# A change to a kernel

A Trainium2 kernel in raw Bass for eight cores. Each change is traced through the code before it is run; then its result is given, and at the end why.

## The inputs

The reference program's inputs, by name, type and shape, before any split over the cores:

~~~text
x: float32 [32, 256, 256]
cond_1024: float32 [32, 256]
L0_cond_router_w: float32 [8, 256]
L0_cond_router_t_w: float32 [8, 256]
L0_cond_router_bias: float32 [8]
L0_cond_sw1: float32 [512, 256]
L0_cond_sw3: float32 [512, 256]
L0_cond_sw2: float32 [256, 512]
L0_cond_rw1: float32 [8, 128, 256]
L0_cond_rw2: float32 [8, 256, 128]
L1_cond_Wx: float32 [256, 256]
L1_cond_Wh: float32 [256, 256]
L1_cond_b: float32 [256]
~~~

## The kernel

This version passes the check below. Parts that the changes do not touch are left out, as marked.

~~~python
# ... lines 1 to 3 stand in the diff
F32 = mybir.dt.float32
F32R = mybir.dt.float32r
F16 = mybir.dt.float16
ALU = mybir.AluOpType
ACT = mybir.ActivationFunctionType
AX = mybir.AxisListType
P = 128
CORES = 8
BATCH, TIME, DIM = 32, 256, 256
SEQS = BATCH // CORES
EXPERTS = 8
HIDDEN_SHARED = 512
KT = DIM // P
STEPS = 64
CHUNKS = TIME // STEPS
TOK = STEPS * SEQS
SHARED = HIDDEN_SHARED // P
BLOCKS = SHARED + EXPERTS
TILES = 2 * SHARED + EXPERTS
EPS = 1e-9
Z_SCALE = 2.0 ** 8
COND = 0
RW = COND + KT * SEQS
RT = RW + KT * EXPERTS
RB = RT + KT * EXPERTS
RANK = RB + EXPERTS
EYE = RANK + EXPERTS
WH = EYE + P
# ... lines 32 to 40 stand in the diff
UNIT_COLS = KT * P
UNIT_MMS = 6
CHUNK_MMS = len(UNITS) * UNIT_MMS
LOADS = [u.split() for u in ("T0", "T1", "T2 T3", "T4 T5", "T6 T7", "T8 T9", "D0 D1", "T10 T11", "D2 D3", "T12 T13",
                             "T14 T15", "D4 D5", "D6 D7", "D8 D9", "D10 D11")]
# ... lines 46 to 49 left out
for _piece in LOADS:
    _ends.append(_ends[-1] + len(_piece) * UNIT_COLS)
PIECES = list(zip(_ends, _ends[1:])) + [(WX, W_COLS)]
X_AFTER = (5, 7, 11)
def place(unit):
    return PLACES.index(unit) * UNIT_COLS
FIRST_SPLITS = [(place(f"T{i}"), place(f"T{i}") + 2 * UNIT_COLS) for i in (4, 6, 8, 10, 12, 14, 0, 2)]
LATER_SPLITS = ([(place(f"D{b}"), place(f"D{b}") + UNIT_COLS) for b in range(BLOCKS)]
                + [(WX + k * DIM, WX + (k + 1) * DIM) for k in range(KT)])
# ... lines 59 to 64 stand in the diff
TURN_STEP = 1
LOW_ROW = 32
BIAS_MMS = KT
INPUT_MMS = BIAS_MMS * 3 * KT
INPUT_LAG = 3
AHEAD, BEHIND = 2, 4
WARM_UPS = 9
def plan():
    blocks = [[], [-2] * AHEAD + [-1] * BEHIND] + [[] for _ in range(2, CHUNKS)]
    inputs = [[] for _ in range(CHUNKS)]
# ... lines 75 to 81 stand in the diff
                inputs[n] += [t] * INPUT_RATE
                free -= INPUT_RATE
        for _ in range(free):
            if len(blocks[c]) == CHUNK_MMS and c + 1 < CHUNKS:
                c += 1
            (blocks[c] if len(blocks[c]) < CHUNK_MMS else idle).append(t)
    assert all(inputs[n][-1] <= n * STEPS - 3 for n in range(1, CHUNKS))
    return blocks, inputs, idle
RATE, INPUT_RATE = 3, 2
MORE_STEPS = 8
BLOCK_STEPS, INPUT_STEPS, IDLE_STEPS = plan()
def work_tables(c):
    pe, act, dve = {}, {}, {}
    tile_step = {}
    for mm, t in enumerate(BLOCK_STEPS[c]):
        unit, n = UNITS[mm // UNIT_MMS], mm % UNIT_MMS
        pe.setdefault(t, []).append((unit[0], int(unit[1:]), n))
        if unit[0] == "T" and n == UNIT_MMS - 1:
            tile_step[int(unit[1:])] = t
    made = []
    for b in range(BLOCKS):
# ... lines 103 to 114 stand in the diff
        act.setdefault(split, []).append(("high", b))
        dve.setdefault(split + 1, []).append(("low", b))
    last = BLOCK_STEPS[c][-1]
    for k in range(KT):
        dve.setdefault(last + 1 + k, []).append(("residual", k))
        act.setdefault(last + 2 + k, []).append(("high_x1", k))
        dve.setdefault(last + 3 + k, []).append(("low_x1", k))
    for n, t in enumerate(INPUT_STEPS[c]):
        pe.setdefault(t, []).append(("I", n, 0))
# ... lines 124 to 130 stand in the diff
    t = 0
    for what, by in wants:
        while (any(t in ACT_WORK[c] for c in range(CHUNKS)) or any(t + 1 in DVE_WORK[c] for c in range(CHUNKS))
               or (t + 1) % GROUP == ADD_SLOT):
            t += 1
        assert t + 2 <= by, (what, t, by)
# ... lines 137 to 166 stand in the diff
            return ctx.enter_context(nc.sbuf_tensor(name, shape, dt))
        def pb(name, shape):
            return ctx.enter_context(nc.psum_tensor(name, shape, F32))
        def sem(name):
            return ctx.enter_context(nc.semaphore(name))
        probe = sb("probe", [P, 1])
        w_raw = sb("w_raw", [P, W_COLS])
        w_hi = sb("w_hi", [P, W_COLS], F32R)
        w_lo = sb("w_lo", [P, W_COLS], F32R)
        small = sb("small", [P, S_COLS])
        x = sb("x", [P, CHUNKS, KT, TOK])
        x_hi = sb("x_hi", [P, CHUNKS, KT, TOK], F32R)
        x_lo = sb("x_lo", [P, CHUNKS, KT, TOK], F32R)
        x1 = [sb(f"x1_{p}", [P, KT, TOK]) for p in range(2)]
        x1_hi = sb("x1_hi", [P, KT, TOK], F32R)
        x1_lo = sb("x1_lo", [P, KT, TOK], F32R)
        gate_bc = [sb(f"gate_bc{p}", [P, TOK // P, EXPERTS, P]) for p in range(2)]
        g = [sb(f"g{i}", [P, TOK]) for i in range(BLOCKS)]
        hs_first = sb("hs_first", [P, BLOCKS, TOK])
        u = [sb(f"u{i}", [P, TOK]) for i in range(2)]
        hs = [sb(f"hs{i}", [P, TOK]) for i in range(4)]
        hs_hi = [sb(f"hs_hi{i}", [P, TOK], F32R) for i in range(6)]
        hs_lo = [sb(f"hs_lo{i}", [P, TOK], F32R) for i in range(6)]
        cond_t = sb("cond_t", [P, KT, P])
        cond_s = sb("cond_s", [P, KT * SEQS])
        wh_hi = sb("wh_hi", [P, KT * DIM], F16)
        wh_lo = sb("wh_lo", [P, KT * DIM], F16)
        state_parts = [sb(f"state_parts{i}", [P, KT, 2 * SEQS], F16) for i in range(4)]
        b_raw = sb("b_raw", [LOW_ROW + 1, DIM])
# ... lines 196 to 202 stand in the diff
        gate_twice = sb("gate_twice", [P, TOK // P, LOW_ROW + EXPERTS])
        gate_parts = sb("gate_parts", [LOW_ROW + EXPERTS, TOK], F32R)
        pick = sb("pick", [LOW_ROW + EXPERTS, EXPERTS], F32R)
        rec = [pb(f"rec{p}", [P, 512]) for p in range(2)]
# ... lines 207 to 214 stand in the diff
                  for n in range(2)]
        probe_set = sem("probe_set")
        small_loaded = sem("small_loaded")
        wh_loaded = sem("wh_loaded")
        b_loaded = sem("b_loaded")
        x_loaded = [sem(f"x_loaded{c}") for c in range(CHUNKS)]
        w_loaded = [sem(f"w_loaded{i}") for i in range(len(PIECES))]
        comb_stored = sem("comb_stored")
# ... lines 223 to 228 left out
        gate_loaded = [sem(f"gate_loaded{c}") for c in range(CHUNKS)]
# ... lines 230 to 232 left out
        wx_scaled = sem("wx_scaled")
        x_hi_done = sem("x_hi_done")
        x_lo_done = sem("x_lo_done")
        t_bias_done = sem("t_bias_done")
# ... lines 237 to 249 stand in the diff
        block_done = sem("block_done")
        x1_done = sem("x1_done")
        x1_hi_done = sem("x1_hi_done")
        x1_lo_done = sem("x1_lo_done")
# ... lines 254 to 263 left out
        z_done = sem("z_done")
        h_hi_done = sem("h_hi_done")
        h_done = sem("h_done")
# ... lines 267 to 269 left out
        def z(t, m=None, steps=1):
            bank, at = rec[(t // STEPS) % 2], (t % STEPS) * SEQS
            if m is not None:
                return bank[:, m * TOK + at:m * TOK + at + steps * SEQS]
            return bank[:, 0:KT * TOK].rearrange("p (m n) -> p m n", m=KT)[:, :, at:at + SEQS]
        def state(t, steps=1):
            at = (t % GROUP) * SEQS
            return h[(t // GROUP) % 2][:, :, at:at + steps * SEQS]
        def high_part(t):
            return state_parts[(t - 1) % 4][:, :, SEQS:2 * SEQS]
        def low_part(t):
            return state_parts[t % 4][:, :, 0:SEQS]
        def up_bank(c, tile):
            return up[(c * TILES + tile) % UP_BANKS][:, 0:TOK]
        def piece_of(col):
            return next(i for i, (a, b) in enumerate(PIECES) if a <= col < b)
        def splits_to(col):
            return next(i for i, (a, b) in enumerate(SPLITS) if a <= col < b) + 1
# ... lines 288 to 290 left out
        def _(sp):
            def load_x(c):
                sp.dma_start(x[:, c], x_in[c]).then_inc(x_loaded[c], 16)
            def load_w(n):
                a, b = PIECES[n]
                sp.dma_start(w_raw[:, a:b], w_in[a * P:b * P].rearrange("(p n) -> p n", p=P)).then_inc(w_loaded[n], 16)
            load_x(0)
            for n in range(len(PIECES)):
                load_w(n)
                for c, after in enumerate(X_AFTER):
                    if n == after:
                        load_x(c + 1)
            sp.dma_start(small[:, WH:], s_in[:, WH:]).then_inc(wh_loaded, 16)
# ... lines 304 to 321 stand in the diff
                    sp.wait_ge(hs_done, (c + 1) * BLOCKS)
                    gates_in(c + 2)
                sp.wait_ge(out_done, (c + 1) * GROUPS)
                for k in range(KT):
                    store(c, k, slice(0, TOK))
            late = TOK - GROUP * SEQS
            sp.wait_ge(out_done, CHUNKS * GROUPS - 1)
            for k in range(KT):
                store(CHUNKS - 1, k, slice(0, late))
            sp.wait_ge(out_done, CHUNKS * GROUPS)
            store(CHUNKS - 1, slice(0, KT), slice(late, TOK))
            sp.wait_ge(out_stored, 16 * (KT * CHUNKS + 1))
        @block.tensor
        def _(pe):
            def mm(dst, w, v, start=False, stop=False):
                return pe.matmul(dst, w, v, start=start, stop=stop, skip_group_check=True)
            def time_bias():
                pe.wait_ge(cond_tiled, 1)
                for k in range(KT):
                    ins = mm(bias_bank[:, 0:EXPERTS], cond_t[:, k, :],
                             small[:, RT + k * EXPERTS:RT + (k + 1) * EXPERTS], k == 0, k == KT - 1)
                ins.then_inc(t_bias_done, 1)
            def logits(c):
                if c == 0:
                    pe.wait_ge(small_loaded, 16)
# ... lines 347 to 359 stand in the diff
                    pe.wait_ge(t_bias_copied, 1)
                    for n in range(TILES_OF):
# ... lines 362 to 370 stand in the diff
                if n == 0:
                    pe.wait_ge(picks_made, 2)
                    pe.wait_ge(gate_lo_done, 1)
                if n == 3:
                    pe.wait_ge(hs_done, SHARED + 2)
                for e in (2 * n, 2 * n + 1):
                    rows = pick[:, e:e + 1].broadcast_to([LOW_ROW + EXPERTS, P])
                    ins = mm(spread[e], rows, gate_parts[:, :], e % 2 == 0, True)
# ... lines 379 to 382 left out
                pe.wait_ge(w_lo_done, splits_to(col))
            def up_wait(c, i):
                back, prev = divmod(c * TILES + i - UP_BANKS, TILES)
                if c == 1 and i == 1:
# ... lines 387 to 397 stand in the diff
                pe.wait_ge(w_loaded[piece_of(col)], 16)
                if i == 0:
                    pe.wait_ge(x_loaded[0], 16)
                for k in range(KT):
                    ins = mm(up_bank(0, i), w_raw[:, col + k * P:col + (k + 1) * P], x[:, 0, k, :], k == 0, k == KT - 1)
                ins.then_inc(up_done, 1)
            def up_mm(c, i, n):
                part, k = divmod(n, KT)
# ... lines 406 to 420 left out
                ins = mm(up_bank(c, i), w[:, col:col + P], v[:, c, k, :], n == 0, n == UNIT_MMS - 1)
                if n == UNIT_MMS - 1:
                    ins.then_inc(up_done, 1)
            def down_whole(b, halves):
                pe.wait_ge(hs_done, b + 1)
                col = place(f"D{b}")
                pe.wait_ge(w_loaded[piece_of(col)], 16)
                for m in halves:
                    ins = mm(first_sums[m], w_raw[:, col + m * P:col + (m + 1) * P], hs_first[:, b, :],
                             b == 0, b == BLOCKS - 1)
                    if m == 0 and b == BLOCKS - 1:
# ... lines 432 to 434 left out
            def down_mm(c, b, n):
                part, m = divmod(n, KT)
                col = place(f"D{b}") + m * P
                if n == 0:
                    pe.wait_ge(hs_hi_done, (c - 1) * BLOCKS + b + 1)
# ... lines 440 to 445 left out
                if part == 2 and m == 0:
                    pe.wait_ge(hs_lo_done, (c - 1) * BLOCKS + b + 1)
                w = w_lo if part == 1 else w_hi
                v = hs_lo[b % 6] if part == 2 else hs_hi[b % 6]
                ins = mm(acc[:, m, :], w[:, col:col + P], v[:, :], b == 0 and n == 0, b == BLOCKS - 1 and part == 2)
# ... lines 451 to 456 stand in the diff
                    pe.wait_ge(hs_done, BLOCKS)
                mm(rec[c % 2][:, m * TOK:(m + 1) * TOK], b_parts[:, m * P:(m + 1) * P], ones[:, :], m == 0)
            def input_whole(k):
                if k == 0:
                    pe.wait_ge(wx_scaled, 1)
                pe.wait_ge(x1_done, k + 1)
                for m in range(KT):
                    col = WX + k * DIM + m * P
                    ins = mm(rec[0][:, m * TOK:(m + 1) * TOK], w_raw[:, col:col + P], x1[0][:, k, :])
                if k == KT - 1:
                    ins.then_inc(input_done, 1)
            def input_mm(c, n):
# ... lines 469 to 478 left out
                ins = mm(rec[c % 2][:, m * TOK:(m + 1) * TOK], w[:, col:col + P], v[:, k, :])
                if n == INPUT_MMS - 1:
                    ins.then_inc(input_done, 1)
            def moe(c, t):
                for what, i, n in PE_WORK[c].get(t, ()):
                    if what == "T":
                        up_mm(c, i, n)
                    if what == "D":
# ... lines 487 to 491 left out
            def wh(part, k, m):
                return part[:, k * DIM + m * P:k * DIM + (m + 1) * P]
            def start_state():
                pe.wait_ge(wh_loaded, 16)
                pe.wait_ge(cond_scaled, 1)
                for m in range(KT):
                    for k in range(KT):
                        mm(z(0, m), small[:, WH + k * DIM + m * P:WH + k * DIM + (m + 1) * P],
                           cond_s[:, k * SEQS:(k + 1) * SEQS])
            def weights_low(t):
# ... lines 502 to 505 left out
                for m in range(KT):
                    for k in range(KT):
                        mm(z(t + 1, m), wh(wh_lo, k, m), high_part(t)[:, k, :])
            def weights_high(t):
                pe.wait_ge(h_lo_done, t + 1)
                if (t + 2) % STEPS:
                    for m in range(KT):
                        for k in range(KT):
                            ins = mm(z(t + 1, m, 2), wh(wh_hi, k, m), state_parts[t % 4][:, k, :])
                else:
                    for m in range(KT):
                        for k in range(KT):
                            ins = mm(z(t + 1, m), wh(wh_hi, k, m), low_part(t)[:, k, :])
# ... lines 519 to 521 left out
            def first_high(t):
                for m in range(KT):
                    for k in range(KT):
                        ins = mm(z(t + 1, m), wh(wh_hi, k, m), high_part(t)[:, k, :])
                ins.then_inc(first_high_done, 1)
            pe.wait_ge(ones_set, 1)
            for _ in range(WARM_UPS):
                mm(acc[:, :, :], ones[:, 0:P],
                   ones[:, :].rearrange("p (o n) -> p o n", o=1).broadcast_to([P, KT, TOK]), True)
            for what, n in map(parted, FIRST_PE):
                if what == "time_bias":
                    time_bias()
                if what == "logits":
                    logits(n)
                if what == "turn_gates":
                    turn_gates(n)
# ... lines 538 to 541 left out
                elif what == "T":
                    for mm_ in range(UNIT_MMS):
                        up_mm(0, n, mm_)
                if what == "D":
# ... lines 546 to 560 left out
            first_high(0)
            moe(1, -1)
            for t in range(TIME - 1):
                weights_low(t)
# ... lines 565 to 572 stand in the diff
        def _(act):
            def split(n):
                a, b = SPLITS[n]
                if a < WX:
# ... lines 577 to 581 left out
            def scale_wx():
                act.wait_ge(w_loaded[len(PIECES) - 1], 16)
                act.activation(w_raw[:, WX:W_COLS], w_raw[:, WX:W_COLS], ACT.Copy, scale=Z_SCALE
                               ).then_inc(wx_scaled, 1)
            def split_wh():
                act.wait_ge(wh_loaded, 16)
                act.activation(wh_hi[:, :], small[:, WH:WH + KT * DIM], ACT.Copy, scale=Z_SCALE).then_inc(wh_hi_done, 1)
            def split_x(c):
                act.wait_ge(x_loaded[c], 16)
                act.copy(x_hi[:, c], x[:, c]).then_inc(x_hi_done, 1)
            def part_x(n):
                c, k = FIRST_X + n // KT, n % KT
                act.wait_ge(x_loaded[c], 16)
                act.copy(x_hi[:, c, k], x[:, c, k]).then_inc(x_hi_done, 1)
            def split_bias():
                act.wait_ge(b_cleared, 2)
                act.wait_ge(b_loaded, 32)
                act.activation(b_parts[0:LOW_ROW + 1, :], b_raw[:, :], ACT.Copy, scale=Z_SCALE).then_inc(b_hi_done, 1)
            def scores(i):
                a, b = ROUTE_TILES[i]
                act.wait_ge(router_step[i], LOGIT_OPS)
                act.activation(per_token["score"][:, a:b, :], per_token["logit"][:, a:b, :], ACT.Sigmoid
                               ).then_inc(score_done, 1)
            def squash(c, b):
                tile = 2 * b if b < SHARED else b + SHARED
                act.wait_ge(up_done, c * TILES + tile + 1)
                if c > 0:
                    act.wait_ge(hs_done, (c - 1) * BLOCKS + b + 1)
# ... lines 610 to 616 stand in the diff
                if (c - 1) * BLOCKS + b >= 6:
                    act.wait_ge(block_done, c * BLOCKS + b - 5)
                act.copy(hs_hi[b % 6][:, :], hs[b % 4][:, :]).then_inc(hs_hi_done, 1)
            def high_x1(c, k):
# ... lines 621 to 623 left out
                act.copy(x1_hi[:, k, :], x1[c % 2][:, k, :]).then_inc(x1_hi_done, 1)
# ... lines 625 to 632 left out
            def later(t):
                what, n = ACT_LATER.get(t, ("", 0))
                if what == "split":
                    split(n)
                if what == "part_x":
                    part_x(n)
            def state_high(t):
                if t == 1 or t % STEPS == 0 and t > 0:
                    act.wait_ge(first_high_done, t // STEPS + 1)
                act.activation(high_part(t), z(t), ACT.Tanh, scale=1.0 / Z_SCALE).then_inc(h_hi_done, 1)
            def state_full(t):
                if t > 0:
                    act.wait_ge(z_done, t)
                act.activation(state(t), z(t), ACT.Tanh, scale=1.0 / Z_SCALE).then_inc(h_done, 1)
            act.dma_start(small[:, 0:WH], s_in[:, 0:WH]).then_inc(small_loaded, 16)
            act.wait_ge(probe_set, 1)
            act.activation(probe[:, :], probe[:, :], ACT.Sigmoid)
            for what, n in map(parted, FIRST_ACT):
                if what == "x":
                    split_x(n)
                if what == "split":
                    split(n)
                if what == "wx":
                    scale_wx()
                if what == "wh":
                    split_wh()
                if what == "bias":
# ... lines 660 to 667 stand in the diff
            state_high(0)
            state_full(0)
            state_high(1)
            moe(1, -1)
            for t in range(TIME - 1):
                state_full(t + 1)
                if t + 2 < TIME - 1:
                    state_high(t + 2)
# ... lines 676 to 681 stand in the diff
            pool.memset(ones[:, :].bitcast(F32), 1.0).then_inc(ones_set, 1)
            pool.memset(b_parts[:, :].bitcast(F32), 0.0).then_inc(b_cleared, 1)
            pool.memset(b_raw[:, :], 0.0).then_inc(b_cleared, 1)
            pool.memset(pick[:, :].bitcast(F32), 0.0).then_inc(picks_cleared, 1)
            pool.memset(gate_twice[:, :, :], 0.0).then_inc(gate_twice_cleared, 1)
            pool.wait_ge(small_loaded, 16)
            pool.tensor_copy(cond_t[:, :, :].rearrange("p k (t b) -> p k t b", b=SEQS),
                             small[:, COND:COND + KT * SEQS].rearrange("p (k o b) -> p k o b", k=KT, o=1)
                             .broadcast_to([P, KT, P // SEQS, SEQS])).then_inc(cond_tiled, 1)
        @block.vector
        def _(dve):
# ... lines 693 to 702 left out
            def low_wh():
                dve.wait_ge(wh_hi_done, 1)
                dve.scalar_tensor_tensor(out=wh_lo[:, :], in0=small[:, WH:WH + KT * DIM], scalar=Z_SCALE,
                                         in1=wh_hi[:, :], op0=ALU.mult, op1=ALU.subtract).then_inc(wh_lo_done, 1)
# ... lines 707 to 709 left out
            def each(v):
                p, n = v.shape
                return v.rearrange("p (t o) -> p t o", o=1).broadcast_to([p, n, EXPERTS])
            def per_expert(v, tiles):
                return v.rearrange("p (o e) -> p o e", o=1).broadcast_to([P, tiles, EXPERTS])
            def routing(i, op):
                a, b = ROUTE_TILES[i]
                n, done = b - a, router_step[i]
                logit, score, sel, hit, mask1, mask, comb = (
                    per_token[k][:, a:b, :] for k in ("logit", "score", "sel", "hit", "first", "mask", "comb"))
                top, den = (per_tile[k][:, a:b] for k in ("top", "den"))
# ... lines 721 to 727 stand in the diff
                else:
                    dve.wait_ge(done, op)
                if op == 0:
                    raw = turned[i][:, 0:n * EXPERTS].rearrange("p (t e) -> p t e", t=n)
                    ins = dve.tensor_tensor(logit, raw, t_bias_all, ALU.add)
                elif op == 1:
                    ins = dve.tensor_tensor(sel, score, bias, ALU.add)
# ... lines 735 to 738 left out
                elif op in (4, 10):
                    ins = dve.tensor_tensor(hit, hit, rank, ALU.mult)
# ... lines 741 to 744 left out
                elif op == 7:
                    ins = dve.scalar_tensor_tensor(out=sel, in0=mask1, scalar=-3.0e38, in1=sel, op0=ALU.mult,
                                                   op1=ALU.add)
                elif op == 13:
                    ins = dve.tensor_tensor(mask, mask1, mask, ALU.add)
                elif op == 14:
                    ins = dve.tensor_tensor(comb, mask, score, ALU.mult)
                elif op == 15:
                    ins = dve.tensor_reduce(den, comb, AX.X, ALU.add)
                elif op == 16:
                    ins = dve.scalar_tensor_tensor(out=mask, in0=each(den), scalar=EPS, in1=mask, op0=ALU.is_le,
                                                   op1=ALU.mult)
                elif op == 17:
                    ins = dve.tensor_scalar(den, den, EPS, None, ALU.add)
                elif op == 18:
                    ins = dve.reciprocal(den, den)
                elif op == 19:
                    ins = dve.tensor_tensor(comb, comb, each(den), ALU.mult)
                else:
                    out = comb
                    if i == 0:
# ... lines 766 to 768 left out
                        out = gate_twice[:, :, col:col + EXPERTS]
                    ins = dve.scalar_tensor_tensor(out=out, in0=mask, scalar=0.5, in1=comb, op0=ALU.mult, op1=ALU.max)
                ins.then_inc(done, 1)
            def split_gates():
                dve.wait_ge(comb_turned[0], 1)
                dve.tensor_copy(gate_parts[:, :], first_gates[0:LOW_ROW + EXPERTS, 0:TOK]).then_inc(gate_hi_done, 1)
                dve.wait_ge(gate_hi_done, 1)
# ... lines 776 to 784 stand in the diff
                for row in (0, LOW_ROW):
                    rows = slice(row, row + EXPERTS)
                    dve.tensor_copy(pick[rows, :], small[rows, EYE + row:EYE + row + EXPERTS]).then_inc(picks_made, 1)
            def scale_condition():
                dve.wait_ge(small_loaded, 16)
                dve.tensor_scalar(cond_s[:, :], small[:, COND:COND + KT * SEQS], Z_SCALE, None, ALU.mult
                                  ).then_inc(cond_scaled, 1)
            def copy_time_bias():
                dve.wait_ge(t_bias_done, 1)
                dve.tensor_copy(t_bias[:, :], bias_bank[:, 0:EXPERTS]).then_inc(t_bias_copied, 1)
            def low_bias():
                dve.wait_ge(b_hi_done, 1)
                rows = slice(LOW_ROW, LOW_ROW + 1)
# ... lines 798 to 815 stand in the diff
                else:
                    e = b - SHARED
                    if c == 0:
# ... lines 819 to 828 stand in the diff
                    dve.wait_ge(block_done, c * BLOCKS + b - 5)
                dve.tensor_tensor(hs_lo[b % 6][:, :], hs[b % 4][:, :], hs_hi[b % 6][:, :].bitcast(F32), ALU.subtract
                                  ).then_inc(hs_lo_done, 1)
            def residual(c, m):
                if c == 0 and m == 0:
                    dve.wait_ge(left_done, 1)
                elif c == 0 or m == 0:
                    dve.wait_ge(block_done, (c + 1) * BLOCKS)
                    if c >= 2:
                        dve.wait_ge(out_stored, 16 * KT * (c - 1))
                dve.scalar_tensor_tensor(out=x1[c % 2][:, m, :], in0=first_sums[m] if c == 0 else acc[:, m, :],
                                         scalar=1.0 / 3.0, in1=x[:, c, m, :],
                                         op0=ALU.mult, op1=ALU.add).then_inc(x1_done, 1)
            def low_x1(c, k):
                dve.wait_ge(x1_hi_done, (c - 1) * KT + k + 1)
                if c > 1:
                    dve.wait_ge(input_done, c)
                dve.tensor_tensor(x1_lo[:, k, :], x1[c % 2][:, k, :], x1_hi[:, k, :].bitcast(F32), ALU.subtract
# ... lines 847 to 854 stand in the diff
                        low(c, b)
                    if what == "residual":
                        residual(c, b)
                    if what == "low_x1":
                        low_x1(c, b)
            def later(t):
                what, n = DVE_LATER.get(t, ("", 0))
                if what == "split":
# ... lines 863 to 865 left out
            def add_states(n):
                dve.wait_ge(h_done, (n + 1) * GROUP)
                c, at = n // GROUPS, n % GROUPS * GROUP * SEQS
                tokens = x1[c % 2][:, :, at:at + GROUP * SEQS]
                dve.tensor_tensor(tokens, state(n * GROUP, GROUP), tokens, ALU.add).then_inc(out_done, 1)
# ... lines 871 to 873 left out
            for what, n in map(parted, FIRST_DVE):
                if what == "pick":
                    make_picks()
                if what == "cond":
                    scale_condition()
                if what == "time_bias":
                    copy_time_bias()
                if what == "bias":
                    low_bias()
                if what == "wh":
                    low_wh()
                if what == "low_x":
                    low_x(n)
                if what == "low":
                    low_split(n)
                if what in ("first_route", "later_route"):
# ... lines 890 to 899 stand in the diff
                    residual(0, n)
            state_low(0)
            for t in range(TIME - 1):
                if t + 1 < TIME - 1:
                    state_low(t + 1)
# ... lines 905 to 912 stand in the diff
def kernel(x, cond_1024, L0_cond_router_w, L0_cond_router_t_w, L0_cond_router_bias, L0_cond_sw1,
           L0_cond_sw3, L0_cond_sw2, L0_cond_rw1, L0_cond_rw2, L1_cond_Wx, L1_cond_Wh, L1_cond_b):
    import numpy as np
    import concourse.bacc as bacc
    from concourse.bass_utils import run_bass_kernel_spmd
# ... lines 918 to 922 left out
    x_np = np.asarray(x).reshape(CORES, SEQS, CHUNKS, STEPS, KT, P).transpose(0, 2, 5, 4, 3, 1)
    x_np = np.ascontiguousarray(x_np).reshape(CORES, CHUNKS, P, KT, TOK)
    w1, w3, wx = cols(L0_cond_sw1), cols(L0_cond_sw3), rows(L1_cond_Wx)
    sw2, rw1, rw2 = np.asarray(L0_cond_sw2), np.asarray(L0_cond_rw1), np.asarray(L0_cond_rw2)
    def unit(name):
        i = int(name[1:])
        if name[0] == "T" and i < 2 * SHARED:
            return (w3 if i % 2 else w1).reshape(P, KT, SHARED, P)[:, :, i // 2].reshape(P, UNIT_COLS)
        if name[0] == "T":
            return rw1[i - 2 * SHARED].reshape(P, KT, P).transpose(2, 1, 0).reshape(P, UNIT_COLS)
        if i < SHARED:
            return sw2[:, i * P:(i + 1) * P].T
        return rw2[i - SHARED].T
    w_np = np.concatenate([np.concatenate([unit(name) for name in piece], axis=1).reshape(-1) for piece in LOADS]
                          + [wx.reshape(-1)])
    bias = np.broadcast_to(np.asarray(L0_cond_router_bias)[None, :], (P, EXPERTS))
    rank = np.broadcast_to(np.arange(EXPERTS, 0, -1, dtype=np.float32)[None, :], (P, EXPERTS))
# ... lines 940 to 942 left out
    for n in range(CORES):
        cond = np.asarray(cond_1024)[n * SEQS:(n + 1) * SEQS]
        s_np = np.concatenate([cols(cond), cols(L0_cond_router_w), cols(L0_cond_router_t_w), bias, rank, eye,
                               rows(L1_cond_Wh)], axis=1)
        maps.append({"x_in": x_np[n], "w_in": w_np, "s_in": np.ascontiguousarray(s_np), "b_in": b_np})
    nc = bacc.Bacc("TRN2", target_bir_lowering=False, num_devices=CORES)
    ins = [nc.dram_tensor(n, a.shape, F32, kind="ExternalInput").ap() for n, a in maps[0].items()]
    scratch = nc.dram_tensor("scratch", (LATER_TILES * EXPERTS, P), F32, kind="Internal").ap()
    out = nc.dram_tensor("out", (P, CHUNKS, KT, TOK), F32, kind="ExternalOutput").ap()
    moe_rnn(nc, *ins, scratch, out)
    results = run_bass_kernel_spmd(nc, maps, core_ids=list(range(CORES))).results
    got = np.stack([np.asarray(r["out"]) for r in results])
    got = got.reshape(CORES, P, CHUNKS, KT, STEPS, SEQS).transpose(0, 5, 2, 4, 3, 1)
    return np.ascontiguousarray(got).reshape(BATCH, TIME, DIM)
~~~

## The check

Each version is built for the chip and then run in the instruction-level simulator with its race detector on. The run must end, and the outputs must be finite and agree with the reference within bounds. A version can fail by a data race, a semaphore race, a deadlock, NaN or inf, wrong values, a read of memory that it has not written, or a refusal by the build. The simulator fills memory that was never written with NaN and refuses most reads of bytes that still belong to an earlier tile.

## Change 1, to the kernel above

~~~diff
--- before.py
+++ after.py
@@ -1,3 +1,4 @@
+import math
 from contextlib import ExitStack
 import concourse.bass as bass
 from concourse import mybir
@@ -32,9 +33,11 @@
 S_COLS = WH + KT * DIM
 TILES_OF = TOK // P
 ALL_TILES = CHUNKS * TILES_OF
-ROUTE_TILES = [(0, TILES_OF), (TILES_OF, ALL_TILES)]
+ROUTE_TILES = [(0, TILES_OF), (TILES_OF, 2 * TILES_OF), (2 * TILES_OF, ALL_TILES)]
+PASSES = len(ROUTE_TILES)
 LATER_TILES = ALL_TILES - TILES_OF
-LOGIT_OPS, ROUTER_OPS = 1, [22, 21]
+LOGIT_OPS, ROUTER_OPS = 1, [22, 21, 21]
+LOGIT_STEPS = range(3, 35, 4)
 UP_BANKS = 3
 UNITS = ("T0 T1 T2 T3 T4 T5 D0 T6 T7 D1 T8 D2 T9 D3 T10 T11 D4 T12 D5 T13 D6 T14 D7 T15 "
          "D8 D9 D10 D11").split()
@@ -59,6 +62,7 @@
 SPLITS = FIRST_SPLITS + LATER_SPLITS
 FIRST_X = 2
 WHOLE_T = 4
+EARLY_D = 6
 GROUP = 16
 GROUPS = STEPS // GROUP
 ADD_SLOT = 3
@@ -75,7 +79,7 @@
     idle = []
     c = 1
     for t in range(TIME - 1):
-        free = RATE + (t < MORE_STEPS)
+        free = RATE + (t < MORE_STEPS) - (t in LOGIT_STEPS)
         for n in range(1, CHUNKS):
             whole, lagged = len(blocks[n]) == CHUNK_MMS, blocks[n] and blocks[n][-1] + INPUT_LAG <= t
             if whole and len(inputs[n]) < (BIAS_MMS + INPUT_MMS if lagged else BIAS_MMS):
@@ -103,12 +107,13 @@
         if b < SHARED:
             gate, value = tile_step[2 * b], tile_step[2 * b + 1]
             act.setdefault(gate + 1, []).append(("squash", b))
-            dve.setdefault(gate + 2, []).append(("half_silu", b))
+            dve.setdefault(gate + 2, []).append(("half", b))
             made.append(max(gate + 3, value + 1))
         else:
             tile = tile_step[b + SHARED]
             act.setdefault(tile + 1, []).append(("squash", b))
-            made.append(tile + 2)
+            dve.setdefault(tile + 2, []).append(("half", b))
+            made.append(tile + 3)
         dve.setdefault(made[b], []).append(("product", b))
     for b in range(BLOCKS):
         split = made[b] + (2 if made[b] + 1 in act else 1)
@@ -124,7 +129,8 @@
     return pe, act, dve
 PE_WORK, ACT_WORK, DVE_WORK = zip(*([{}] * 3 if c == 0 else work_tables(c) for c in range(CHUNKS)))
 def later_tables():
-    wants = [(("split", len(FIRST_SPLITS) + b), BLOCK_STEPS[1][UNITS.index(f"D{b}") * UNIT_MMS]) for b in range(BLOCKS)]
+    wants = [(("split", len(FIRST_SPLITS) + b), BLOCK_STEPS[1][UNITS.index(f"D{b}") * UNIT_MMS])
+             for b in range(EARLY_D, BLOCKS)]
     wants += [(("split", len(FIRST_SPLITS) + BLOCKS + k), INPUT_STEPS[1][BIAS_MMS]) for k in range(KT)]
     wants += [(("part_x", (c - FIRST_X) * KT + k), BLOCK_STEPS[c][0]) for c in range(FIRST_X, CHUNKS) for k in range(KT)]
     act, dve = {}, {}
@@ -137,30 +143,40 @@
         act[t], dve[t + 1] = what, what
         t += 1
     return act, dve
+def routing_steps():
+    steps = [LOGIT_STEPS[-1] + 2]
+    t = steps[0] + 2
+    while len(steps) < ROUTER_OPS[-1]:
+        busy = (any(t in DVE_WORK[c] for c in range(CHUNKS)) + (t in DVE_LATER) + (t % GROUP == ADD_SLOT))
+        steps += [t] * (2, 1, 0, 0)[busy]
+        t += 1
+    return steps
 FIRST_PE = (
     "T0 T1 time_bias logits0 T2 T3 T4 T5 T6 T7 T8 T9 D0 D1 T10 T11 turn_gates0 D2 T12 T13 spread0 spread1 spread2 "
-    "D3 T14 T15 left4 spread3 left5 left6 logits1 left7 left8 left9 logits2 left10 left11 right4 logits3 right5 right6 "
+    "D3 T14 T15 left4 spread3 left5 left6 logits1 left7 left8 left9 left10 left11 right4 right5 right6 "
     "right7 right8 start right9 right10 right11 inputs"
 ).split()
 FIRST_ACT = (
-    "x0 squash0 split0 scores0 squash1 split1 squash2 split2 squash3 split3 squash4 split4 squash5 x1 split5 split6 "
-    "split7 squash6 squash7 squash8 squash9 bias squash10 wh squash11 wx scores1 gelu"
+    "x0 squash0 split0 scores0 squash1 split1 squash2 split2 squash3 split3 squash4 split4 squash5 split5 squash6 "
+    "squash7 squash8 squash9 bias squash10 wh squash11 wx x1 split6 split7 scores1 split8 split9 split10 split11 split12 split13"
 ).split()
 FIRST_DVE = (
-    "low_x0 half_silu0 product0 cond pick time_bias first_route0 low0 first_route1 first_route2 first_route3 "
-    "first_route4 half_silu1 first_route5 first_route6 product1 low1 first_route7 first_route8 half_silu2 "
-    "first_route9 first_route10 product2 low2 first_route11 first_route12 half_silu3 first_route13 first_route14 "
+    "low_x0 half0 product0 cond pick time_bias first_route0 low0 first_route1 first_route2 first_route3 "
+    "first_route4 half1 first_route5 first_route6 product1 low1 first_route7 first_route8 half2 "
+    "first_route9 first_route10 product2 low2 first_route11 first_route12 half3 first_route13 first_route14 "
     "product3 low3 first_route15 first_route16 first_route17 first_route18 first_route19 first_route20 "
-    "first_route21 low4 low_x1 split_gates low5 low6 low7 bias wh product4 product5 product6 product7 product8 "
-    "product9 product10 product11 residual0 later_route0 later_route1 later_route2 later_route3 later_route4 later_route5 "
-    "later_route6 later_route7 later_route8 later_route9 later_route10 later_route11 later_route12 "
+    "first_route21 half4 low4 half5 split_gates low5 half6 half7 product4 product5 half8 product6 half9 product7 bias product8 "
+    "half10 product9 half11 product10 product11 wh later_route0 later_route1 later_route2 later_route3 later_route4 later_route5 "
+    "later_route6 later_route7 residual0 later_route8 later_route9 later_route10 later_route11 later_route12 "
     "later_route13 later_route14 residual1 later_route15 later_route16 later_route17 later_route18 later_route19 "
-    "later_route20"
+    "later_route20 low_x1 low6 low7 low8 low9 low10 low11 low12 low13"
 ).split()
 def parted(step):
     what = step.rstrip("0123456789")
     return what, int(step[len(what):] or 0)
 ACT_LATER, DVE_LATER = later_tables()
+ROUTING_STEPS = routing_steps()
+LAST_TURN = ROUTING_STEPS[-1] + 1
 def moe_rnn(nc, x_in, w_in, s_in, b_in, scratch, out):
     with ExitStack() as ctx:
         def sb(name, shape, dt=F32):
@@ -196,7 +212,7 @@
         b_parts = sb("b_parts", [P, DIM], F32R)
         ones = sb("ones", [P, TOK], F32R)
         t_bias = sb("t_bias", [P, EXPERTS])
-        comb_t = sb("comb_t", [LATER_TILES * EXPERTS, P])
+        comb_t = [None] + [sb(f"comb_t{i}", [(b - a) * EXPERTS, P]) for i, (a, b) in list(enumerate(ROUTE_TILES))[1:]]
         per_token = {n: sb(n, [P, CHUNKS * TOK // P, EXPERTS])
                      for n in ("logit", "score", "sel", "hit", "first", "mask", "comb")}
         per_tile = {n: sb(n, [P, CHUNKS * TOK // P]) for n in ("top", "den")}
@@ -207,8 +223,9 @@
         spare = [pb(f"spare{i}", [P, 512]) for i in range(2)]
         up = [pb(f"up{i}", [P, 512]) for i in range(UP_BANKS)]
         acc = pb("acc", [P, KT, TOK])
-        turned, bias_bank = [spare[1], up[2]], rec[0]
-        first_gates, later_gates = rec[0], spare[0]
+        turned, bias_bank = [spare[1], up[2], rec[1]], rec[0]
+        turned_gates = [rec[0], spare[0], rec[1][:, TOK:]]
+        first_gates = turned_gates[0]
         first_sums = [acc[:, 0, :], rec[1][:, 0:TOK]]
         h = [bank_[:, :].rearrange("p (m n) -> p m n", m=KT) for bank_ in (spare[1], spare[0])]
         spread = [bank_[:, n * TOK:(n + 1) * TOK] for bank_ in (rec[0], *spare, rec[0])
@@ -237,13 +254,13 @@
         t_bias_copied = sem("t_bias_copied")
         logits_done = sem("logits_done")
         score_done = sem("score_done")
-        router_step = [sem(f"router_step{i}") for i in range(2)]
+        router_step = [sem(f"router_step{i}") for i in range(PASSES)]
         left_done = sem("left_done")
-        comb_turned = [sem(f"comb_turned{i}") for i in range(2)]
+        comb_turned = [sem(f"comb_turned{i}") for i in range(PASSES)]
         comb_copied = sem("comb_copied")
         up_done = sem("up_done")
         act_done = sem("act_done")
-        u_done = sem("u_done")
+        half_done = sem("half_done")
         hs_done = sem("hs_done")
         hs_hi_done = sem("hs_hi_done")
         hs_lo_done = sem("hs_lo_done")
@@ -304,18 +321,20 @@
             sp.wait_ge(b_cleared, 2)
             for row in (0, LOW_ROW):
                 sp.dma_start(b_raw[row:row + 1, :], b_in).then_inc(b_loaded, 16)
-            def gates_out():
-                sp.wait_ge(comb_copied, 1)
-                sp.dma_start(scratch[:, :], comb_t[:, :]).then_inc(comb_stored, 16)
-                sp.wait_ge(comb_stored, 16)
+            def gates_out(i):
+                a, b = ((n - TILES_OF) * EXPERTS for n in ROUTE_TILES[i])
+                sp.wait_ge(comb_copied, i)
+                sp.dma_start(scratch[a:b, :], comb_t[i][:, :]).then_inc(comb_stored, 16)
+                sp.wait_ge(comb_stored, 16 * i)
             def gates_in(c):
                 rows = scratch[(c - 1) * 2 * EXPERTS:c * 2 * EXPERTS, :].rearrange("(o r) n -> o (r n)", o=1)
                 sp.dma_start(gate_bc[c % 2][:, :, :, :].rearrange("p s e n -> p (s e n)"),
                              rows.broadcast_to([P, EXPERTS * TOK])).then_inc(gate_loaded[c], 16)
             def store(c, k, cols):
                 sp.dma_start(out[:, c, k, cols], x1[c % 2][:, k, cols]).then_inc(out_stored, 16)
-            gates_out()
+            gates_out(1)
             gates_in(1)
+            gates_out(2)
             gates_in(2)
             for c in range(CHUNKS - 1):
                 if 1 <= c and c + 2 < CHUNKS:
@@ -347,13 +366,21 @@
                 if c > 0:
                     pe.wait_ge(x_loaded[c], 16)
                 if c == 1:
-                    pe.wait_ge(act_done, SHARED + 7)
+                    pe.wait_ge(half_done, SHARED + 7)
                 for i in range(TILES_OF):
-                    n = i if c == 0 else (c - 1) * TILES_OF + i
                     for k in range(KT):
-                        ins = mm(turned[c > 0][:, n * EXPERTS:(n + 1) * EXPERTS], x[:, c, k, i * P:(i + 1) * P],
-                                 small[:, RW + k * EXPERTS:RW + (k + 1) * EXPERTS], n == 0 and k == 0)
+                        ins = mm(turned[c][:, i * EXPERTS:(i + 1) * EXPERTS], x[:, c, k, i * P:(i + 1) * P],
+                                 small[:, RW + k * EXPERTS:RW + (k + 1) * EXPERTS], i == 0 and k == 0)
                 ins.then_inc(logits_done, 1)
+            def later_logit(n):
+                tile, k = divmod(n, KT)
+                c, i = 2 + tile // TILES_OF, tile % TILES_OF
+                if tile % TILES_OF == 0 and k == 0:
+                    pe.wait_ge(x_loaded[c], 16)
+                ins = mm(turned[2][:, tile * EXPERTS:(tile + 1) * EXPERTS], x[:, c, k, i * P:(i + 1) * P],
+                         small[:, RW + k * EXPERTS:RW + (k + 1) * EXPERTS], n == 0)
+                if n == len(LOGIT_STEPS) - 1:
+                    ins.then_inc(logits_done, 1)
             def turn_gates(i):
                 pe.wait_ge(router_step[i], ROUTER_OPS[i])
                 if i == 0:
@@ -362,9 +389,11 @@
                         ins = pe.transpose(first_gates[0:LOW_ROW + EXPERTS, n * P:(n + 1) * P], gate_twice[:, n, :],
                                            small[:, EYE:EYE + P])
                 else:
-                    pe.wait_ge(hs_done, SHARED + 4)
-                    ins = pe.transpose(later_gates[0:LATER_TILES * EXPERTS, 0:P],
-                                       per_token["comb"][:, TILES_OF:, :].rearrange("p t e -> p (t e)"),
+                    a, b = ROUTE_TILES[i]
+                    if i == 1:
+                        pe.wait_ge(hs_done, SHARED + 4)
+                    ins = pe.transpose(turned_gates[i][0:(b - a) * EXPERTS, 0:P],
+                                       per_token["comb"][:, a:b, :].rearrange("p t e -> p (t e)"),
                                        small[:, EYE:EYE + P])
                 ins.then_inc(comb_turned[i], 1)
             def spread_gates(n):
@@ -387,11 +416,11 @@
                     pe.wait_ge(router_step[1], LOGIT_OPS)
                 if back >= 0:
                     if prev >= 2 * SHARED:
-                        pe.wait_ge(act_done, back * BLOCKS + prev - SHARED + 1)
+                        pe.wait_ge(half_done, back * BLOCKS + prev - SHARED + 1)
                     elif prev % 2:
                         pe.wait_ge(hs_done, back * BLOCKS + prev // 2 + 1)
                     else:
-                        pe.wait_ge(u_done, back * SHARED + prev // 2 + 1)
+                        pe.wait_ge(half_done, back * BLOCKS + prev // 2 + 1)
             def up_whole(i):
                 up_wait(0, i)
                 col = place(f"T{i}")
@@ -451,6 +480,8 @@
                 if n == UNIT_MMS - 1:
                     ins.then_inc(block_done, 1)
             def bias_mm(c, m):
+                if c == 1 and m == 0:
+                    pe.wait_ge(comb_copied, PASSES - 1)
                 if c == 0 and m == 0:
                     pe.wait_ge(ones_set, 1)
                     pe.wait_ge(b_lo_done, 1)
@@ -565,8 +596,12 @@
                 weights_high(t)
                 if t == TURN_STEP:
                     turn_gates(1)
+                if t == LAST_TURN:
+                    turn_gates(2)
                 for c in range(1, CHUNKS):
                     moe(c, t)
+                if t in LOGIT_STEPS:
+                    later_logit(LOGIT_STEPS.index(t))
                 for _ in range(IDLE_STEPS.count(t)):
                     mm(up[0][:, 0:TOK], ones[:, 0:P], ones[:, :], True)
         @block.scalar
@@ -610,7 +645,7 @@
                 if b < SHARED:
                     ins = act.activation(g[b][:, :], up_bank(c, tile), ACT.Tanh, scale=0.5)
                 else:
-                    ins = act.activation(g[b][:, :], up_bank(c, tile), ACT.Gelu)
+                    ins = act.activation(g[b][:, :], up_bank(c, tile), ACT.Erf, scale=math.sqrt(0.5))
                 ins.then_inc(act_done, 1)
             def high(c, b):
                 act.wait_ge(hs_done, c * BLOCKS + b + 1)
@@ -660,8 +695,6 @@
                     split_bias()
                 if what == "scores":
                     scores(n)
-                if what == "gelu":
-                    act.activation(probe[:, :], probe[:, :], ACT.Gelu)
                 if what == "squash":
                     squash(0, n)
             act.wait_ge(input_done, 1)
@@ -676,6 +709,8 @@
                 for c in range(1, CHUNKS):
                     moe(c, t)
                 later(t)
+                if t == ROUTING_STEPS[0] + 1:
+                    scores(2)
         @block.gpsimd
         def _(pool):
             pool.memset(probe[:, :], 0.0).then_inc(probe_set, 1)
@@ -721,7 +756,7 @@
                 bias, rank, t_bias_all = (per_expert(v, n) for v in (
                     small[:, RB:RB + EXPERTS], small[:, RANK:RANK + EXPERTS], t_bias[:, :]))
                 if op == 0:
-                    dve.wait_ge(logits_done, (1, CHUNKS)[i])
+                    dve.wait_ge(logits_done, i + 1)
                     dve.wait_ge(t_bias_copied, 1)
                 elif op == LOGIT_OPS:
                     dve.wait_ge(score_done, i + 1)
@@ -776,9 +811,10 @@
                 low = slice(LOW_ROW, LOW_ROW + EXPERTS)
                 dve.tensor_tensor(gate_parts[low, :], first_gates[low, 0:TOK], gate_parts[low, :].bitcast(F32),
                                   ALU.subtract).then_inc(gate_lo_done, 1)
-            def copy_gates():
-                dve.wait_ge(comb_turned[1], 1)
-                dve.tensor_copy(comb_t[:, :], later_gates[0:LATER_TILES * EXPERTS, 0:P]).then_inc(comb_copied, 1)
+            def copy_gates(i):
+                dve.wait_ge(comb_turned[i], 1)
+                a, b = ROUTE_TILES[i]
+                dve.tensor_copy(comb_t[i][:, :], turned_gates[i][0:(b - a) * EXPERTS, 0:P]).then_inc(comb_copied, 1)
             def make_picks():
                 dve.wait_ge(small_loaded, 16)
                 dve.wait_ge(picks_cleared, 1)
@@ -798,18 +834,22 @@
                 dve.scalar_tensor_tensor(out=b_parts[rows, :], in0=b_raw[rows, :], scalar=Z_SCALE,
                                          in1=b_parts[rows, :].bitcast(F32), op0=ALU.mult, op1=ALU.subtract
                                          ).then_inc(b_lo_done, 1)
-            def half_silu(c, j):
-                dve.wait_ge(act_done, c * BLOCKS + j + 1)
-                if j >= 2:
-                    dve.wait_ge(hs_done, c * BLOCKS + j - 1)
-                dve.scalar_tensor_tensor(out=u[j % 2][:, :], in0=g[j][:, :], scalar=1.0, in1=up_bank(c, 2 * j),
-                                         op0=ALU.add, op1=ALU.mult).then_inc(u_done, 1)
+            def half(c, b):
+                dve.wait_ge(act_done, c * BLOCKS + b + 1)
+                if b < SHARED:
+                    if b >= 2:
+                        dve.wait_ge(hs_done, c * BLOCKS + b - 1)
+                    into, tile = u[b % 2], 2 * b
+                else:
+                    into, tile = g[b], b + SHARED
+                dve.scalar_tensor_tensor(out=into[:, :], in0=g[b][:, :], scalar=1.0, in1=up_bank(c, tile),
+                                         op0=ALU.add, op1=ALU.mult).then_inc(half_done, 1)
             def product(c, b):
                 into = hs_first[:, b, :] if c == 0 else hs[b % 4][:, :]
                 if (c - 1) * BLOCKS + b >= 4:
                     dve.wait_ge(hs_lo_done, (c - 1) * BLOCKS + b - 3)
                 if b < SHARED:
-                    dve.wait_ge(u_done, c * SHARED + b + 1)
+                    dve.wait_ge(half_done, c * BLOCKS + b + 1)
                     dve.wait_ge(up_done, c * TILES + 2 * b + 2)
                     dve.scalar_tensor_tensor(out=into, in0=u[b % 2][:, :], scalar=0.5,
                                              in1=up_bank(c, 2 * b + 1), op0=ALU.mult, op1=ALU.mult).then_inc(hs_done, 1)
@@ -819,10 +859,11 @@
                         dve.wait_ge(gate_spread, e // 2 + 1)
                     elif e == 0:
                         dve.wait_ge(gate_loaded[c], 16)
-                    dve.wait_ge(act_done, c * BLOCKS + b + 1)
+                    dve.wait_ge(half_done, c * BLOCKS + b + 1)
                     halves = [v.rearrange("p (s n) -> p s n", s=2) for v in (into, g[b][:, :])]
                     gates = spread[e].rearrange("p (s n) -> p s n", s=2) if c == 0 else gate_bc[c % 2][:, :, e, :]
-                    dve.tensor_tensor(halves[0], halves[1], gates, ALU.mult).then_inc(hs_done, 1)
+                    dve.scalar_tensor_tensor(out=halves[0], in0=halves[1], scalar=0.5, in1=gates,
+                                             op0=ALU.mult, op1=ALU.mult).then_inc(hs_done, 1)
             def low(c, b):
                 dve.wait_ge(hs_hi_done, (c - 1) * BLOCKS + b + 1)
                 if (c - 1) * BLOCKS + b >= 6:
@@ -847,8 +888,8 @@
                                   ).then_inc(x1_lo_done, 1)
             def moe(c, t):
                 for what, b in DVE_WORK[c].get(t, ()):
-                    if what == "half_silu":
-                        half_silu(c, b)
+                    if what == "half":
+                        half(c, b)
                     if what == "product":
                         product(c, b)
                     if what == "low":
@@ -890,10 +931,8 @@
                     routing(0 if what == "first_route" else 1, n)
                 if what == "split_gates":
                     split_gates()
-                if what == "copy_gates":
-                    copy_gates()
-                if what == "half_silu":
-                    half_silu(0, n)
+                if what == "half":
+                    half(0, n)
                 if what == "product":
                     product(0, n)
                 if what == "residual":
@@ -905,8 +944,13 @@
                 for n in range(1, CHUNKS):
                     moe(n, t)
                 later(t)
+                for op in range(ROUTER_OPS[2]):
+                    if ROUTING_STEPS[op] == t:
+                        routing(2, op)
                 if t == TURN_STEP + 1:
-                    copy_gates()
+                    copy_gates(1)
+                if t == LAST_TURN + 1:
+                    copy_gates(2)
                 if t >= GROUP and t % GROUP == ADD_SLOT:
                     add_states(t // GROUP - 1)
             add_states(TIME // GROUP - 1)
~~~

### Trace

1. The hunks in order.
- `import math`.
- `ROUTE_TILES` becomes three passes: tiles 0-1, 2-3 and 4-7. `LOGIT_STEPS` is 3, 7, ..., 31, eight steps.
- `EARLY_D = 6`. `plan` gives up one matmul at each logit step.
- `work_tables` adds a `half` step for experts, so their product moves to tile+3. `later_tables` starts at D6. `routing_steps` is new.
- The three FIRST lists change, with splits 8-13 moved ahead of the loop.
- `comb_t` becomes two tensors. `turned[2]` is `rec[1]`, and `turned_gates[2]` is its upper half.
- `router_step` and `comb_turned` grow to three. `u_done` becomes `half_done`.
- `gates_out`, `logits`, `later_logit`, `turn_gates`, `up_wait` and a wait in `bias_mm` change.
- Gelu becomes Erf plus `half`. `product`, `copy_gates` and the loop calls follow.

2. `plan` for chunk 1. There are 28 units × 6 = 168 matmuls. Six come before step 0. Steps 0-7 give 8·4−2 = 30 (total 36), steps 8-31 give 72−6 = 66 (102), and steps 32-53 give 66 (168). Bias goes at 54 and the lag opens at 56, so twelve input matmuls at two per step end at 61. Is `inputs[n][-1] <= n * STEPS - 3` broken? It asks 61 ≤ 61, so it holds. Chunk 2 gets 10 matmuls by step 61, finishes at 114, and its inputs end at 122 ≤ 125.

3. Tables for chunk 1. T tiles end at −1, 1, 2, 4, 6, 7, 12, 14, 18, 22, 27, 29, 33, 37, 41, 45.
- Halves: 1, 4, 8, 14, 20, 24, 29, 31, 35, 39, 43, 47.
- Products: 2, 5, 9, 15, 21, 25, 30, 32, 36, 40, 44, 48.
- Highs: 4, 6, 10, 16, 22, 26, 31, 33, 37, 41, 45, 49; lows one step later.
- D0-D11 start at 8, 14, 18, 23, 29, 34, 38, 42, 46, 48, 50, 52, each after its high.
The added step therefore creates no backward wait. In the chunks at three per step, D11 starts about six steps after T15, while its high is at T15+4 or +5.

4. Bank reuse in the loop: does a T wait for a `half` that comes later? T11 starts at 27 and needs T8's half at 20; T12 at 32 needs 24; T15 at 44 needs 35. `half` increments rise with b, so `back * BLOCKS + prev - SHARED + 1` names the right one. For shared gates, `back * BLOCKS + prev // 2 + 1` matches too. Closed.

5. `later_tables`: free slots are 5, 9, 11, 12, 15, 17 (D6-D11), 21, 25 (Wx), 27, 32, 36, 40 (x parts). D6 is wanted at 38, Wx at 56 and chunk 2 at 54, so every assert holds. D0-D5 are split 8-13 in the FIRST lists on both engines, keeping `splits_to` in order.

6. `routing_steps`: op 0 is at 33, after the last logit at 31. DVE_LATER holds 33, 37 and 41 in this range.
- Step 35 has a half and the add slot: 0 ops.
- Steps 36-44 give one each: 9.
- Step 45 gives 2, steps 46-48 give 3 (14), 49 gives 2 (16), 50 and 51 one each (18), 52 two (20).
With op 0 that is 21, so `LAST_TURN` is 53 and the copy is at 54.

7. Does the new `pe.wait_ge(comb_copied, PASSES - 1)` deadlock? PE meets it in `moe` of step 54. The transpose was issued at PE step 53, before that step's `moe`. At step 54 the vector queue runs `state_low(55)`, whose state needs PE's `weights_high(54)`, issued before the waiting bias. Its `residual(1, 0)` needs `block_done` 24, from D11 at PE step 53. Then `copy_gates(2)` raises `comb_copied` to 2. The wait resolves, with one step to spare.

8. `rec[1]` contents. Logit 0 at t = 3 starts the bank. Earlier readers are the `residual(0, 1)` reads of `first_sums[1]`; `input_whole` waits `x1_done` 2 before the loop, which orders them. Steps before 54 write z only in `rec[0]`, because `z` picks the bank by `(t // STEPS) % 2`. One start clears the bits of the whole bank, as the Trainium skill's PSUM page states; tiles 1-3 then overwrite on k = 0 and add on k = 1. Op 0 waits `logits_done` 3, from logits0, logits1 and n = 7. The transpose follows `router_step[2]` 21, hence op 0's read; the bias follows the copy. No collision.

9. `later_logit` indices: n = 0..7 gives tiles 0-3, chunks 2, 2, 3, 3, with `x_loaded` waited at n = 0 and n = 4. Op 0 reads 4·8 = 32 columns, matching. `scores(2)` at ACT step 34 waits op 0; op 1 at 36 waits `score_done` 3. The other passes count 1 and 2.

10. Chunk 0 order. T11 needs half4, which follows first_route21; those routes need logits0 and scores0, already issued. T12 needs half5. T13 needs half6, behind split_gates; turn_gates0 precedes T12. T14 needs half7. T15 needs half8, behind product4 and product5, which need spread0, issued before T14. spread3 needs `hs_done` 6 (product5). logits1 needs `half_done` 11, which is half10; before it stand product8 (spread2) and `bias`, whose ACT half comes before squash10. product10 needs spread3, already ahead of logits1. No cycle.

11. `turned[1]` is `up[2]`. T14 sits in bank 14 % 3 = 2, and half10 is its last reader, so 11 is right. The next user, tile 17, waits `router_step[1]`. Closed.

12. ACT tail: scores1 follows x1 and split7, neither of which waits for later vector work. residual0 now follows later_route7, which needs scores1 only. Splits 8-13 precede the ACT wait on `input_done`. The vector lows come after residual1, so the inputs can proceed.

13. The in-place `half` on `g[b]`: squash → `act_done` → half → `half_done` → product → `hs_done` → next squash. `u` reuse waits `hs_done`. Each `half` and `product` has at most one PSUM tensor input (`up_bank` or `spread`). Values: (erf(x/√2)+1)·x·0.5 is gelu, and the gate multiplies it. The Trainium skill's ScalarE page lists sigmoid, tanh and erf together in one set; whether the simulator evaluates Erf is not stated.

14. Scratch: pass 1 covers rows 0-16, pass 2 rows 16-48, with transposes of 16 and 32 partitions. `gates_in(1)` follows `comb_stored` 16, `gates_in(2)` follows 32, and the second store is issued only after the first wait. Space grows by 512 bytes per partition and two semaphores.

15. Weighing: no fault found. The riskiest access is the chunk 1 bias over `rec[1]` while the last gates sit there; `pe.wait_ge(comb_copied, PASSES - 1)` closes it, and steps 6 and 7 show that it is reachable. A pass is forecast, with Erf support and unprinted lines as the remaining doubt.

Verdict before the run: it passes the check (chance of passing: 86 in 100).

### Result

The version passed the check.

## Why change 1 passed

A near version failed with a data race:

~~~text
PsumBankConflict: PSUM bank conflict (core 0): Activation WRITE(spare0) and the earlier PE WRITE(spare0) both use PSUM bank 2, partitions 0-31, and nothing orders them: the earlier instruction is PE instruction #360 and engine Activation is only synchronized with PE instructions through #357.
Prior Instruction I-634 :  PE Matmult out=[dt.float32@spare0_set+72:[[512, 128], [1, 8]]] in=[dt.float32@small_set+8:[[696, 128], [1, 8]], dt.float32@x_set+1152:[[2048, 128], [1, 128]]] start_tensor_calc=False stop_tensor_calc=False tile_size=(128, 128) tile_position=(0, 0) 
[cut]
~~~

From that version to this one:

~~~diff
--- before.py
+++ after.py
@@ -38,5 +38,5 @@
 LATER_TILES = ALL_TILES - TILES_OF
 LOGIT_OPS, ROUTER_OPS = 1, [22, 21, 21]
-LOGIT_STEPS = range(9, 41, 4)
+LOGIT_STEPS = range(3, 35, 4)
 UP_BANKS = 3
 UNITS = ("T0 T1 T2 T3 T4 T5 D0 T6 T7 D1 T8 D2 T9 D3 T10 T11 D4 T12 D5 T13 D6 T14 D7 T15 "
@@ -224,6 +224,6 @@
         up = [pb(f"up{i}", [P, 512]) for i in range(UP_BANKS)]
         acc = pb("acc", [P, KT, TOK])
-        turned, bias_bank = [spare[1], up[2], spare[0][:, GROUP * SEQS:]], rec[0]
-        turned_gates = [rec[0], spare[0], spare[0][:, TOK - P:TOK]]
+        turned, bias_bank = [spare[1], up[2], rec[1]], rec[0]
+        turned_gates = [rec[0], spare[0], rec[1][:, TOK:]]
         first_gates = turned_gates[0]
         first_sums = [acc[:, 0, :], rec[1][:, 0:TOK]]
@@ -481,4 +481,6 @@
                     ins.then_inc(block_done, 1)
             def bias_mm(c, m):
+                if c == 1 and m == 0:
+                    pe.wait_ge(comb_copied, PASSES - 1)
                 if c == 0 and m == 0:
                     pe.wait_ge(ones_set, 1)
~~~

The place where this could break is the PSUM bank that holds the chunk 2 and 3 logits during the step loop. The near version put them in `spare[0][:, GROUP * SEQS:]`. That bank is also `h[1]`, into which `state_full` writes steps 16 to 31.

Its message names a PE matmul at `spare0_set+72` with `x_set+1152` and `small_set+8`: tile 1, k = 0, so `n == 2`. Under `range(9, 41, 4)` that is step 17. The Activation write is a `state_full`, the only printed ACT instruction that writes PSUM. It was synchronized only through PE instruction #357, while the logit is #360. `later_logit` is issued after the weights that release the state, so `z_done` does not cover it. Disjoint columns do not help: the Trainium skill's PSUM page sets the rule per bank and 32-partition quadrant.

Here `turned[2]` is `rec[1]`, which ACT does not touch until it reads z(64). PE and DVE alone use it before then: logits, op 0 behind `logits_done` 3, the transpose behind `router_step[2]`, then `copy_gates(2)`. `pe.wait_ge(comb_copied, PASSES - 1)` keeps the chunk 1 bias off the bank until that copy. The earlier `LOGIT_STEPS` put the copy at 54, where the bias starts, so the wait can be met.

The trace in hindsight. The forecast was right. Steps 7 and 8 decided it: the bias waits for the copy, and the wait is reachable.

Step 7 is false in "with one step to spare". The copy runs on the vector queue in step 54 and PE waits in its own step 54. A copy one step later would sit behind `state_low(56)`, which by the step's own reasoning needs PE step 55. The spare is zero steps.

Step 8 is sound but argues ACT's absence from `rec[1]` only through "write z only in rec[0]"; that absence is what separates this version from the near one.

The body of `state_low` and the dispatch of bias matmuls are left out, so step 7 leans on them. The line that raises `z_done` is left out too; that it stands at the end of `weights_high` fits the message, since two chunk 1 matmuls lie between #357 and the logit #360 in step 17. The result settles the open doubt of step 13: the simulator evaluates Erf within the bounds. Chip behaviour is not run.

To carry over. When matmuls are moved into a step loop and share a PSUM bank, check every engine that uses that bank during those steps, whatever the columns, and check that any wait added before the bank's next use is met by work that does not need the waiting engine's later steps.
